# A change to a kernel

A Trainium2 kernel in raw Bass. Each change is traced through the code before it is run; then its result is given, and at the end why.

## The inputs

From the reference program:

~~~python
kernel_name = 'mk_gnn_preln_d2_gnn_r8_59d5f4'
~~~

The reference program's inputs, by name, type and shape:

~~~text
x: float32 [1250, 512]
src: int32 [21250]
dst: int32 [21250]
edge_type_4: int32 [21250]
L0_gnn_wc: float32 [512, 512]
L0_gnn_wn: float32 [512, 512]
L0_gnn_bias: float32 [512]
L1_gnn_self_W: float32 [512, 512]
L1_gnn_self_b: float32 [512]
L1_gnn_rel_W: float32 [4, 512, 512]
L1_gnn_rel_b: float32 [4, 512]
L1_gnn_ln1_w: float32 [512]
L1_gnn_ln1_b: float32 [512]
L1_gnn_W1: float32 [512, 1024]
L1_gnn_b1: float32 [1024]
L1_gnn_W2: float32 [1024, 512]
L1_gnn_b2: float32 [512]
L1_gnn_ln2_w: float32 [512]
L1_gnn_ln2_b: float32 [512]
~~~

## The kernel

This version passes the check below. Parts that the changes do not touch are left out, as marked.

~~~python
import concourse.bass as bass
from concourse import mybir
from contextlib import ExitStack
def build_gnn(nc, x, src, dst, etype, wc, wn, bias0, self_w, self_b, rel_w, rel_b, ln1_w, ln1_b, w1, b1, w2, b2,
              ln2_w, ln2_b, out):
    fp32, fp16, i32 = mybir.dt.float32, mybir.dt.float16, mybir.dt.int32
    ALU, ACT, AX = mybir.AluOpType, mybir.ActivationFunctionType, mybir.AxisListType
    N, D = x.shape
    E = src.shape[0]
    R = rel_w.shape[0]
    F = w1.shape[1]
    P = 128
    EPS = 1e-5
    BR = 125
    NB = N // BR
    KD, KF = D // P, F // P
    EP = 125
    EC = E // EP
# ... lines 19 to 23 left out
    PAIR = 2 * P
    NP = (E + NB * (PAIR - 1)) // PAIR
    T = 2 * NP
    DONE = [NP * (j + 1) // NB for j in range(NB)]
    assert T % 8 == 0 and T % 4 == 0
    RING = 10
    BATCH = 8
    WIDE = 96
    assert NP <= WIDE and 4 * WIDE <= 512
    SORTS = -(-EC // BATCH)
    ONEHOTS = T // BATCH
    REP = 8
# ... lines 36 to 43 left out
    EARLY = 2
    ALPHA_IN = [b - EARLY for b in range(NB)]
# ... lines 46 to 49 left out
    RANK_B = [1, 2, 3, 4, 6, 7, 9, 11, 12]
    KEYS_B = [86, 88]
# ... lines 52 to 58 left out
    LISTS_C = NP + 1
# ... lines 60 to 84 left out
    W2_ORDER = [j for s in range(NP + 40) for j, f in w2_at(s) if f == KF - 1]
    W1_ORDER = [u for s in range(NP + 40) for u in w1_at(s)]
    W1_AT = {u: n for n, u in enumerate(W1_ORDER)}
    W2_AT = {j: n for n, j in enumerate(W2_ORDER)}
    assert W2_ORDER == list(range(NB))
    SPLIT_C = [2, 6, 10, 14]
    NORM_AT = {("h1", j): j for j in range(NB)}
    for s in range(NP + 40):
        for j in slots_at(s, -1):
# ... lines 94 to 103 stand in the diff
        TRU["x1", j] = len(TRU)
    MMU_A, MMU_B, MMU_S, MMU_C = NB, 2 * NB, 2 * NB + NB * R, 2 * NB + NB * (R + 1)
    AHEAD = 3
    SELF_IN = [j - AHEAD for j in range(NB)]
    beta_table = nc.dram_tensor("beta_table", [N, 2 * D], fp16, kind="Internal").ap()
    message_table = nc.dram_tensor("message_table", [N, R * 2 * D], fp16, kind="Internal").ap()
    tables = [beta_table, message_table.rearrange("n (r d) -> (n r) d", r=R)]
    ctx = ExitStack()
    with ctx:
        def sb(name, shape, dt=fp32):
            return ctx.enter_context(nc.sbuf_tensor(name, shape, dt))
        def ps(name, shape, dt=fp32):
            return ctx.enter_context(nc.psum_tensor(name, shape, dt))
        def sem(name):
            return ctx.enter_context(nc.semaphore(name))
        def words(shape, dt):
# ... lines 120 to 122 left out
            return -(-(n * (2 if dt == fp16 else 4)) // 32) * 8
        def zone(name, *uses):
            got, most = [], 0
            for use in uses:
                with ExitStack() as stack:
                    got += [stack.enter_context(nc.sbuf_tensor(n, s, d)) for n, s, d in use]
                most = max(most, sum(words(s, d) for _, s, d in use))
            sb(name, [P, most])
            return got
        CW = D + 2
# ... lines 133 to 139 stand in the diff
        ACC = [ACC0, ACC1]
        def h1T(j, part):
            return ACC0[:, j, :].bitcast(fp16)[:, part * KD * BR:(part + 1) * KD * BR]
        REL_W, wn_raw, wc_raw, WN_P, p2_rep, W1_P, W2_P = zone(
            "zone_weights", [("REL_W", [P, R, 2, KD, D], fp16)],
            [("wn_raw", [P, KD, D], fp32), ("wc_raw", [P, KD, D], fp32), ("WN_P", [P, 2, KD, D], fp16),
             ("p2_rep", [EP, EC, REP], fp16)],
            [("W1_P", [P, 2, KD, F], fp16), ("W2_P", [P, 2, KF, D], fp16)])
        SELF_W, beta_out, bias_raw, xq = zone("zone_self", [("SELF_W", [P, 2, KD, D], fp16)],
                                    [("beta_out", [P, 3, 2 * D], fp16), ("bias_raw", [R + 2, D], fp32)], [("xq", [P, 4, D], fp32)])
        raws = [sb("raw", [P, KD * D]), raw1, raw2]
        h0T, msg_out, GP, gl = zone("zone_h0T", [("h0T", [P, 2, NB, KD * BR], fp16)],
                                    [("msg_out", [P, 2, R, 2 * D], fp16)],
                                    [("GP", [P, 2, 2, KF, 2 * BR], fp16), ("gl", [P, 4, 2 * BR], fp32)])
        WC_P, h1, xT = zone("zone_h1", [("WC_P", [P, 2, KD, D], fp16)],
                                 [("h1", [P, 2, D], fp32)],
# ... lines 156 to 177 stand in the diff
        ln1_sb = sb("ln1_sb", [P, 2, KD])
        junk = sb("junk", [P, KF])
        b1_sum = sb("b1_sum", [P, 1])
        ident = sb("ident", [P, P])
        iota16 = sb("iota16", [P, PAIR], fp16)
        iota_f = sb("iota_f", [P, P])
        index_p = sb("index_p", [P, 1])
        zeros16 = sb("zeros16", [P, 4 * WIDE], fp16)
        ones16 = sb("ones16", [P, P], fp16)
        upper16 = sb("upper16", [P, P], fp16)
        twos = sb("twos", [P, P])
        sel_at = sb("sel_at", [P, 2])
        last = sb("last", [EP, NB + 1], fp16)
        counts16 = sb("counts16", [EP, NB], fp16)
        total_i = sb("total_i", [P, NB], i32)
# ... lines 193 to 199 stand in the diff
        tp = sb("tp", [P, NT])
        bsq = sb("bsq", [R + 2, 1])
        t_f = sb("t_f", [P, NT])
        t_q = sb("t_q", [P, NT], i32)
        s_e = sb("s_e", [P, 2, NT], i32)
        s_i = sb("s_i", [P, 2, NT], i32)
        S = s_i[:, 0, :].bitcast(fp32)
# ... lines 207 to 218 left out
        perm_ps = ps("perm_ps", [P, 512])
        mm = [ps(f"mm{n}", [P, 512]) for n in range(2)]
        tr = ps("tr", [P, 512])
        edges_in = sem("edges_in")
        x_in = [sem(f"x_in{c}") for c in range(2)]
        wn_in, wc_in, bias_in, small_in, ln_in = (sem(n) for n in ("wn_in", "wc_in", "bias_in", "small_in", "ln_in"))
# ... lines 225 to 231 stand in the diff
        sums_made, scales_made = sem("sums_made"), sem("scales_made")
        mean0, var0, pow0, rstd0 = (sem(n) for n in ("mean0", "var0", "pow0", "rstd0"))
        var_ready, rstd_made = sem("var_ready"), sem("rstd_made")
        sums0 = sem("sums0")
# ... lines 236 to 241 left out
        sorted_ = sem("sorted")
        lists_ready, perm_free = sem("lists_ready"), sem("perm_free")
# ... lines 244 to 267 left out
        def _(sp):
            for n, e in enumerate((src, dst, etype)):
                for lo, hi in ((0, 112), (112, EP)):
                    sp.dma_start(edges[lo:hi, n, :], e[lo * EC:hi * EC].rearrange("(p j) -> p j", j=EC)
# ... lines 272 to 307 left out
            for j in range(NB):
                sp.wait_ge(keys_made, 1)
# ... lines 310 to 318 left out
                if j == NB - 2:
                    sp.wait_ge(sorted_, 2)
                    for v, to in ((ln1_w, LN1W), (ln1_b, LN1B), (ln2_w, LN2W), (b2, B2), (ln2_b, LN2B)):
                        sp.dma_start(to[:, :], v.partition_broadcast(P)).then_inc(ln_in, 16)
# ... lines 323 to 325 left out
            for j in range(NB):
                sp.wait_ge(keys_made, 2)
                at = sp.value_load(ids[0:1, 1, j:j + 1], min_val=0, max_val=NB - 1)
                sp.wait_ge(y_ready, j + 1)
                for lo, hi in SPLITS:
                    sp.dma_start(outb[lo:hi, bass.ds(at, 1), :], ob[lo:hi, j % 2, :].unsqueeze(1)
# ... lines 332 to 335 left out
        def _(pool):
# ... lines 337 to 340 left out
                nc.gpsimd.tensor_tensor(rstd[0:BR, s:s + 1], var[0:BR, s:s + 1], minus_half[0:BR, 0:1], ALU.pow
                                        ).then_inc(rstd_made, 1)
            nc.gpsimd.iota(iota_f[:, :], [[1, P]], base=0, channel_multiplier=0, allow_small_or_imprecise_dtypes=True)
            nc.gpsimd.iota(index_p[:, :], [[0, 1]], base=0, channel_multiplier=1, allow_small_or_imprecise_dtypes=True
# ... lines 345 to 350 stand in the diff
            nc.gpsimd.memset(tp[:, :], 0.0).then_inc(consts, 1)
            for c, (a, b) in enumerate(XCUT):
                pool.wait_ge(var0, c + 1)
                nc.gpsimd.tensor_tensor(lnsum[0:BR, 3, a:b], lnsum[0:BR, 2, a:b], minus_half[0:BR, 0:b - a], ALU.pow
                                        ).then_inc(pow0, 1)
            pool.wait_ge(placed, 1)
            for b in range(NB):
                nc.gpsimd.memset(ACC0[0:BR, b, :], 0.0).then_inc(acc_clear, 1)
            for l in range(2):
                pool.wait_ge(lists_ready, l + 1)
# ... lines 361 to 366 left out
                def gather(t):
                    n = l * T + t
# ... lines 369 to 375 left out
                for i in range(NP + (TAIL, 40)[l]):
                    for t in range(2 * (i + LEAD), min(2 * (i + LEAD) + 2, T)):
# ... lines 378 to 384 left out
        def _(act):
            steps = [0]
            def done(ins):
                ins.then_inc(act_step, 1)
                steps[0] += 1
                act.wait_ge(act_step, steps[0])
            def square_sum(of, to):
                return nc.scalar.activation(of, of, ACT.Square, accum_out=to)
            def seg_scales(l, n):
# ... lines 394 to 396 left out
                for c in range(min(BY_ACT[l][n], EC - n * BATCH)):
                    col = n * BATCH + c
                    ins = nc.scalar.activation(paid[0:EP, n % 2, c, 1, :], tileh[0:EP, c, :], ACT.Copy,
                                               scale=pay2[:, l, col:col + 1])
                ins.then_inc(paid_2, 1)
            def reps(l):
                act.wait_ge(reps_wanted, l + 1)
                nc.scalar.copy(p1_rep[:, :, :], p116[:, :].unsqueeze(2).to_broadcast([EP, EC, REP])
# ... lines 405 to 446 left out
            def raw_sum(n, to):
                q = RAWS[n]
                act.wait_ge(raw_in[q], 16 * (RAW_USE[n] + 1))
                square_sum(raws[q][:, :], to).then_inc(raw_free[q], 1)
            for n in range(SORTS):
# ... lines 452 to 471 left out
                if n == SUMS_A[R]:
                    act.wait_ge(raw_free[0], R + 1)
                    act.sem_inc(sums_made, 1)
                if n == SCALE_B + 4:
                    act.wait_ge(scales_made, 2)
                    nc.scalar.activation(BIAS[0:R + 2, :], bias_raw[:, :], ACT.Copy, scale=K[0:R + 2, K_BIAS:K_BIAS + 1]
# ... lines 478 to 483 stand in the diff
                nc.scalar.activation(h1T(j, 0), tr[:, 0:KD * BR], ACT.Copy, scale=HS).then_inc(hT_high, 1)
            for i in range(NP + TAIL):
                if i in SPLIT_B:
                    q = SPLIT_B.index(i)
# ... lines 488 to 493 left out
                            act.wait_ge(beta_stored[s], 32 * len(range(s, NB, 3)))
                    act.wait_ge(raw_in[RAWS[n]], 16 * (RAW_USE[n] + 1))
                    to = REL_W[:, q, 0] if q < R else SELF_W[:, 0]
                    nc.scalar.activation(to, raws[RAWS[n]][:, :].rearrange("p (k n) -> p k n", k=KD), ACT.Copy,
# ... lines 498 to 503 stand in the diff
                    if n == 13:
                        act.wait_ge(raw_free[0], RAW_USE[n] + 1)
                        act.sem_inc(sums_made, 1)
                if i == 22:
                    act.wait_ge(raw_free[1], 1)
                    act.wait_ge(raw_free[2], 1)
                if 22 <= i < 22 + NB:
                    nc.scalar.activation(ACC1[0:BR, i - 22, :], zeros16[0:BR, 0:1].to_broadcast([BR, CW]), ACT.Copy
                                         ).then_inc(acc_clear, 1)
                for j in slots_at(i, LAG):
                    act.wait_ge(rstd_made, j + 1)
                    if j >= 2:
                        act.wait_ge(tr_ready, TRU["h1", j - 2] + 1)
# ... lines 517 to 533 left out
            def self_sum(j):
# ... lines 535 to 539 left out
                act.sem_inc(mm_free, 1)
            for j in range(AHEAD):
                self_sum(j)
            for i in range(NP + 40):
# ... lines 544 to 546 left out
                if i in SPLIT_C:
# ... lines 548 to 554 left out
                    if q < 2:
                        to, k = W1_P[:, 0, 2 * h:2 * h + 2], W1C
                        ins = nc.scalar.activation(to, raw[:, :].rearrange("p (k n) -> p k n", k=2), ACT.Copy,
                                                   scale=S[:, k:k + 1])
                    else:
                        to, k = W2_P[:, 0, 4 * h:4 * h + 4], W2C
                        ins = nc.scalar.activation(to, raw[:, :].rearrange("p (k n) -> p k n", k=4), ACT.Copy,
                                                   scale=S[:, k:k + 1])
                    ins.then_inc(w_high, 1)
                for j in slots_at(i, TRANS + 1):
                    g, a = GROUP_OF[j]
                    act.wait_ge(tr_ready, TRU["x1", j] + 1)
                    if g >= 2 and a == 0:
                        act.wait_ge(mm_ready, MMU_C + W1_AT[g - 2, KF - 1] + 1)
                    nc.scalar.activation(xT[:, g % 2, 0, :, a * BR:(a + 1) * BR],
                                         tr[:, 0:KD * BR].rearrange("p (k n) -> p k n", k=KD), ACT.Copy,
# ... lines 571 to 585 left out
        def _(dve):
            steps = [0]
            def mark(ins):
                ins.then_inc(dve_step, 1)
                steps[0] += 1
                return steps[0]
            def settle():
                dve.wait_ge(dve_step, steps[0])
            def done(ins):
                mark(ins)
                settle()
            V = nc.vector
            def rank_blocks(l):
                seg, other = edges[:, l, :], edges[:, 1 - l, :]
                mark(V.tensor_scalar(ia[:, :], seg, MAGIC, None, ALU.mult))
                V.tensor_scalar(p116[:, :], other, 1.0, None, ALU.add).then_inc(reps_wanted, 1)
                settle()
                done(V.tensor_scalar(ib[:, :], ia[:, :], SHIFT, None, ALU.logical_shift_right))
                done(V.tensor_copy(blk16[:, :], ib[:, :]))
                mark(V.scalar_tensor_tensor(out=segf[:, :], in0=blk16[:, :], scalar=float(-BR), in1=seg, op0=ALU.mult,
                                            op1=ALU.add))
            def rank_masks(l):
                settle()
                for k in range(NB):
                    mark(V.tensor_scalar(mask[l][:, k, :], blk16[:, :], float(k), None, ALU.is_equal))
                if l == 0:
                    done(V.tensor_scalar(pay2[:, l, :], segf[:, :], 1.0, None, ALU.add))
                    mark(V.tensor_copy(p2_rep[:, :, :], pay2[:, l, :].unsqueeze(2).to_broadcast([EP, EC, REP])))
                else:
                    done(V.scalar_tensor_tensor(out=pay2[:, l, :], in0=edges[:, 2, :], scalar=float(1 << TYPE_AT),
                                                in1=segf[:, :], op0=ALU.mult, op1=ALU.add))
                    mark(V.tensor_scalar(pay2[:, l, :], pay2[:, l, :], 1.0, None, ALU.add))
                settle()
            def rank_scan(l):
                done(V.tensor_tensor_scan(seen[l][:, :, :].rearrange("p k j -> p (k j)"),
                                          ones16[0:EP, 0:1].to_broadcast([EP, NB * EC]),
                                          mask[l][:, :, :].rearrange("p k j -> p (k j)"), 0.0, ALU.mult, ALU.add))
                done(V.tensor_copy(last[:, 1:NB + 1], seen[l][:, :, EC - 1]))
                V.tensor_tensor(counts16[:, :], last[:, 1:NB + 1], last[:, 0:NB], ALU.subtract).then_inc(counts_made, 1)
            def rank_order(l):
                dve.wait_ge(tr_ready, TRU[f"rank{l}"] + 1)
                below, total = tr[0:EP, 0:NB], tr[:, NB:2 * NB]
                n, v, at = npairs[:, l, :], order[:, l, :], start[:, l, :]
                done(V.tensor_scalar(total_i[:, :], total, float(PAIR - 1), None, ALU.add))
                done(V.tensor_scalar(total_i[:, :], total_i[:, :], 8, None, ALU.logical_shift_right))
                done(V.tensor_copy(n, total_i[:, :]))
                done(V.scalar_tensor_tensor(out=v, in0=n, scalar=16.0, in1=iota_f[:, 0:NB], op0=ALU.mult, op1=ALU.add))
                others = [P, NB, NB]
                done(V.tensor_tensor(less[:, :, :], v.unsqueeze(1).to_broadcast(others),
                                     v.unsqueeze(2).to_broadcast(others), ALU.is_lt))
                done(V.tensor_tensor(lessn[:, :, :], less[:, :, :], n.unsqueeze(1).to_broadcast(others), ALU.mult))
                done(V.tensor_reduce(at, lessn[:, :, :], AX.X, ALU.add))
                done(V.scalar_tensor_tensor(out=place_at[0:EP, l, :], in0=at[0:EP], scalar=float(PAIR), in1=below,
                                            op0=ALU.mult, op1=ALU.add))
                V.sem_inc(tr_free, 1)
                done(V.scalar_tensor_tensor(out=place_at[0:EP, l, :], in0=place_at[0:EP, l, :], scalar=-1.0,
                                            in1=last[:, 0:NB], op0=ALU.add, op1=ALU.subtract))
            def rank_places(l, ks):
                for k in ks:
                    mark(V.scalar_tensor_tensor(out=place[l][:, k, :], in0=seen[l][:, k, :],
                                                scalar=place_at[0:EP, l, k:k + 1], in1=mask[l][:, k, :], op0=ALU.add,
                                                op1=ALU.mult))
            def rank_sum(l):
                settle()
                p = place[l]
                done(V.tensor_tensor(p[:, 0:5, :], p[:, 0:5, :], p[:, 5:10, :], ALU.add))
                done(V.tensor_tensor(p[:, 5:7, :], p[:, 0:2, :], p[:, 2:4, :], ALU.add))
                done(V.tensor_tensor(p[:, 7, :], p[:, 5, :], p[:, 6, :], ALU.add))
                done(V.tensor_tensor(ia[:, :], p[:, 7, :], p[:, 4, :], ALU.add))
                if l == 0:
                    V.sem_inc(placed, 1)
# ... lines 657 to 672 stand in the diff
                done(V.tensor_tensor(lessn[0:1, :, :], less[0:1, :, :],
                                     iota_f[0:1, 0:NB].unsqueeze(1).to_broadcast([1, NB, NB]), ALU.mult))
                done(V.tensor_reduce(ids_f[:, l, :], lessn[0:1, :, :], AX.X, ALU.add))
                done(V.tensor_copy(ids[:, l, :], ids_f[:, l, :]))
                if l:
                    done(V.tensor_tensor(lessn[0:1, :, :], less[0:1, :, :],
                                         slot[0:1, 0, :].unsqueeze(1).to_broadcast([1, NB, NB]), ALU.mult))
                    done(V.tensor_reduce(ids_f[:, 2, :], lessn[0:1, :, :], AX.X, ALU.add))
                    done(V.tensor_copy(ids[:, 2, :], ids_f[:, 2, :]))
                V.sem_inc(keys_made, 1)
            def sort_onehots(l, n):
                cols = min(BATCH, EC - n * BATCH)
                c = slice(n * BATCH, n * BATCH + cols)
                b = n % 2
                def wide(rep, width):
                    return rep[:, c, :].unsqueeze(2).to_broadcast([EP, cols, width // REP, REP])
                def numbers(width):
                    return iota16[0:EP, 0:width].rearrange("p (a r) -> p a r", r=REP).unsqueeze(1).to_broadcast(
                        [EP, cols, width // REP, REP])
                def made(t):
                    return t.rearrange("p c (a r) -> p c a r", r=REP)
                if n >= 2:
# ... lines 695 to 700 stand in the diff
                    dve.wait_ge(paid_1, l * SORTS + n)
                    if ACT_PAID[l * SORTS + n]:
                        dve.wait_ge(paid_2, ACT_PAID[l * SORTS + n])
                V.tensor_tensor(tiles, numbers(WIDE), wide(tile_rep, WIDE), ALU.is_equal).then_inc(tile_made, 1)
                dve.wait_ge(tile_made, l * SORTS + n + 1)
                a = BY_ACT[l][n]
                if cols > a:
                    V.tensor_tensor(made(paid[0:EP, b, a:cols, 1, :]), tiles[:, a:], wide(p2_rep, WIDE)[:, a:], ALU.mult)
                V.tensor_tensor(made(paid[0:EP, b, 0:cols, 0, :]), tiles, wide(p1_rep, WIDE), ALU.mult
                                ).then_inc(paid_1, 1)
            def sorted_lists():
                by_pair = perm_ps[:, 0:4 * WIDE].rearrange("p (f h w) -> p h w f", f=2, h=2)
                return by_pair[:, 0, 0:NP, :], by_pair[:, 1, 0:NP, :]
            def pairs_of(tiles):
                return tiles.rearrange("p (w f) -> p w f", f=2)
            def lists(l):
                dve.wait_ge(sorted_, l + 1)
                p1, p2 = sorted_lists()
                if l == 0:
                    done(V.tensor_scalar(pairs_of(gidx[:, 0, :]), p1, -1.0, 0.0, ALU.add, ALU.max))
                    V.sem_inc(lists_ready, 1)
                else:
                    done(V.tensor_scalar(pairs_of(pay_i[:, 2, :]), p1, -1.0, 0.0, ALU.add, ALU.max))
                    mark(V.tensor_scalar(pay_i[:, 2, :], pay_i[:, 2, :], R, None, ALU.mult))
                    done(V.tensor_copy(pairs_of(pay_i[:, 0, :]), p2))
                    mark(V.tensor_scalar(pay_i[:, 1, :], pay_i[:, 0, :], TYPE_AT, None, ALU.logical_shift_right))
                    done(V.tensor_scalar(pay_i[:, 0, :], pay_i[:, 0, :], 2 ** TYPE_AT - 1, None, ALU.bitwise_and))
# ... lines 728 to 743 stand in the diff
            key_regs = [dve.alloc_register(f"key{u}") for u in range(4)]
            keys = [None] * 4
            def add_pair(l, i):
                if i % 4 == 0:
                    dve.load(key_regs, key_row[0:1, l, i:i + 4])
                    keys[:] = [dve.snap(r, min_val=0, max_val=NB - 1) for r in key_regs]
                n = l * NP + i
                dve.wait_ge(tile_done, 2 * (n + 1))
                dve.wait_ge(added, n)
                a = ACC[l][0:BR, bass.ds(keys[i % 4], 1), 0:D + 1]
                V.tensor_tensor(a, a, pair[n % 2][0:BR, 0:D + 1].unsqueeze(1), ALU.add).then_inc(added, 1)
# ... lines 755 to 758 left out
            def moments(of, s):
                done(V.bn_stats(stats[0:BR, s, :], of))
                done(V.bn_aggr(mv[0:BR, s, :], stats[0:BR, s, :]))
                mark(V.tensor_scalar(negmu[0:BR, s:s + 1], mv[0:BR, s, 0:1], -1.0, None, ALU.mult))
                V.tensor_scalar(var[0:BR, s:s + 1], mv[0:BR, s, 1:2], EPS, None, ALU.add).then_inc(var_ready, 1)
            def scales(a, b, name):
                dve.wait_ge(tr_ready, TRU[name] + 1)
                w = slice(a, b)
                done(V.tensor_copy(t_f[:, w], tr[:, 32:32 + b - a]))
                V.sem_inc(tr_free, 1)
# ... lines 769 to 771 left out
                done(V.tensor_scalar(t_q[:, w], t_f[:, w].bitcast(i32), 24, None, ALU.logical_shift_right))
                mark(V.tensor_scalar(s_e[:, 0, w], t_q[:, w], -1, 205, ALU.mult, ALU.add))
# ... lines 774 to 780 left out
            V.sem_inc(cleared, 1)
            dve.wait_ge(consts, 2)
            mark(V.tensor_scalar(upper16[:, :], iota_f[:, :], index_p[:, 0:1], None, ALU.is_gt))
            mark(V.tensor_scalar(ident[:, :], iota_f[:, :], index_p[:, 0:1], None, ALU.is_equal))
            done(V.tensor_scalar(sel_at[:, 0:1], index_p[:, :], 32.0, -32.0, ALU.is_ge, ALU.mult))
            done(V.tensor_tensor(sel_at[:, 1:2], sel_at[:, 0:1], index_p[:, :], ALU.add))
            done(V.tensor_scalar(SEL[:, :, :], iota16[:, 0:R + 2].unsqueeze(2).to_broadcast([P, R + 2, BR]),
                                 sel_at[:, 1:2], HS, ALU.is_equal, ALU.mult))
            V.sem_inc(cleared, 1)
# ... lines 790 to 794 left out
            scales(WN, WC, "scale_a")
            done(V.tensor_scalar(const(K_WN), RS[:, WN:WN + 1], 32.0, None, ALU.mult))
            V.sem_inc(scales_made, 1)
# ... lines 798 to 815 left out
            rank_tiles(0)
# ... lines 817 to 826 left out
            def weight_low(n, of, to, high, k):
                dve.wait_ge(w_high, n)
                return V.scalar_tensor_tensor(out=to, in0=of, scalar=S[0:to.shape[0], k:k + 1], in1=high, op0=ALU.mult,
                                              op1=ALU.subtract)
            for n in range(SORTS):
# ... lines 832 to 845 left out
                if n == SCALE_B:
                    dve.wait_ge(sums_made, 2)
                    done(V.tensor_scalar(tp[:, SELF:SELF + 1], tp[:, SELF:SELF + 1], float(KD + 1), None, ALU.add))
                    V.scalar_tensor_tensor(out=tp[0:R + 2, WC:W1C], in0=ident[0:R + 2, 0:R + 2], scalar=bsq[:, :],
                                           in1=tp[0:R + 2, WC:W1C], op0=ALU.mult, op1=ALU.add).then_inc(sums_made, 1)
                if n == SCALE_B + 3:
                    scales(WC, W1C, "scale_b")
                    mark(V.tensor_scalar(const(K_WC), RS[:, WC:WC + 1], 1.0 / HS, None, ALU.mult))
                    done(V.tensor_reduce(const(K_MIN), S[:, REL:SELF], AX.X, ALU.min))
                    mark(V.tensor_scalar(const(K_SELF), RS[:, SELF:SELF + 1], 1.0 / HS, None, ALU.mult))
                    mark(V.tensor_scalar(K[:, K_REL:K_REL + R], RS[:, REL:SELF], const(K_MIN), TO_TABLE, ALU.mult,
                                         ALU.mult))
                    done(V.reciprocal(const(K_MSG), const(K_MIN)))
                    mark(V.tensor_scalar(const(K_MSG), const(K_MSG), 32.0, None, ALU.mult))
                    done(V.tensor_tensor(sq6[:, :], S[0:R + 2, WC:W1C], ident[0:R + 2, 0:R + 2], ALU.mult))
                    done(V.tensor_reduce(K[0:R + 2, K_BIAS:K_BIAS + 1], sq6[:, :], AX.X, ALU.add))
                    V.sem_inc(scales_made, 1)
            def add_alpha(b):
                u = MMU_A + b
                dve.wait_ge(mm_ready, u + 1)
# ... lines 866 to 880 stand in the diff
            for i in range(NP + TAIL):
                if i % 4 == 0 and 4 <= i < NP - 4:
                    onehots(0, i // 4 + 1)
                for b in range(EARLY, NB):
                    if ALPHA_IN[b] + 1 == i:
                        add_alpha(b)
                if i < NP:
                    add_pair(0, i)
                for j in slots_at(i, -1):
# ... lines 890 to 897 left out
                    done(V.scalar_tensor_tensor(out=a.unsqueeze(1), in0=a.unsqueeze(1), scalar=inv[0:BR, j:j + 1],
# ... lines 899 to 902 left out
                    V.tensor_copy(XA[0:BR, at, :], a.unsqueeze(1)).then_inc(x_kept, 1)
                for q in range(R + 1):
                    if SPLIT_B[q] + 1 == i:
                        to = REL_W[:, q] if q < R else SELF_W[:, :]
                        n = 5 + q
                        weight_low(4 + q, raws[RAWS[n]][:, :].rearrange("p (k n) -> p k n", k=KD), to[:, 1],
                                   to[:, 0], REL + q).then_inc(w_low, 1)
                        dve.wait_ge(w_low, 4 + q)
                        V.sem_inc(raw_free[RAWS[n]], 1)
                if i == SELF_PLUS:
                    dve.wait_ge(raw_in[RAWS[5 + R]], 16 * (RAW_USE[5 + R] + 1))
                    for k in range(KD):
                        d = raws[RAWS[5 + R]][:, k * D + k * P:k * D + (k + 1) * P]
                        ins = V.tensor_tensor(d, d, ident[:, :], ALU.add)
                        if k == KD - 1:
                            ins.then_inc(self_plus, 1)
                        else:
                            mark(ins)
                if i == RANK_B[0]:
                    rank_blocks(1)
                if i == RANK_B[1]:
                    rank_masks(1)
                if i == RANK_B[2]:
                    rank_scan(1)
                if i == RANK_B[4]:
                    rank_order(1)
                if i == RANK_B[5]:
                    rank_places(1, range(5))
                if i == RANK_B[6]:
                    rank_places(1, range(5, NB))
                if i == RANK_B[7]:
# ... lines 934 to 945 stand in the diff
                    settle()
                    V.tensor_tensor(tp[:, W1C:W1C + 1], tp[:, W1C:W1C + 1], b1_sum[:, :], ALU.add).then_inc(sums_made, 1)
                if i == SCALE_C:
                    scales(W1C, NT, "scale_c")
                    mark(V.tensor_scalar(const(K_X), S[:, LNW:LNW + 1], 2.0 ** -5, None, ALU.mult))
                    done(V.tensor_tensor(const(K_PRE), RS[:, LNW:LNW + 1], RS[:, W1C:W1C + 1], ALU.mult))
                    mark(V.tensor_scalar(const(K_PRE), const(K_PRE), 2.0 ** 5, None, ALU.mult))
# ... lines 953 to 956 left out
                    V.sem_inc(scales_made, 1)
                for j in slots_at(i, TRANS + 1):
                    dve.wait_ge(hT_high, j + 1)
                    V.scalar_tensor_tensor(out=h1T(j, 1), in0=tr[:, 0:KD * BR], scalar=HS, in1=h1T(j, 0), op0=ALU.mult,
                                           op1=ALU.subtract).then_inc(hT_low, 1)
                    dve.wait_ge(hT_low, j + 1)
                    V.sem_inc(tr_free, 1)
                if i == LISTS_C:
                    lists(1)
                    seg_reps(1)
# ... lines 967 to 969 left out
                for j, m in units_at(i):
# ... lines 971 to 977 left out
                    V.sem_inc(mm_free, 1)
# ... lines 979 to 982 left out
            def second_norm(j):
                dve.wait_ge(w2_ready, j + 1)
                done(V.scalar_tensor_tensor(out=xq[0:BR, j % 4, :], in0=perm_ps[0:BR, :],
                                            scalar=K[0:BR, K_OUT:K_OUT + 1], in1=xq[0:BR, j % 4, :], op0=ALU.mult,
                                            op1=ALU.add))
                V.sem_inc(w2_free, 1)
                v = xq[0:BR, j % 4, :]
                moments(v, 2 + j % 2)
                mark(V.scalar_tensor_tensor(out=v, in0=v, scalar=mv[0:BR, 2 + j % 2, 0:1], in1=LN2W[0:BR, :],
                                            op0=ALU.subtract, op1=ALU.mult))
            def output(j):
# ... lines 994 to 999 left out
                done(V.scalar_tensor_tensor(out=v, in0=v, scalar=rstd[0:BR, 2 + j % 2:3 + j % 2], in1=LN2B[0:BR, :],
                                            op0=ALU.mult, op1=ALU.add))
                V.tensor_tensor(ob[0:BR, j % 2, :].unsqueeze(1), v.unsqueeze(1), XA[0:BR, at, :], ALU.add
                                ).then_inc(y_ready, 1)
            for i in range(NP + 40):
                if i % 4 == 0 and 4 <= i < NP - 4:
# ... lines 1006 to 1013 left out
                if i < NP:
                    add_pair(1, i)
                for j in slots_at(i, -1):
                    dve.wait_ge(added, NP + DONE[j])
# ... lines 1018 to 1025 left out
                    done(V.scalar_tensor_tensor(out=v.unsqueeze(1), in0=ACC1[0:BR, j, 0:D].unsqueeze(1),
# ... lines 1027 to 1029 left out
                    mark(V.scalar_tensor_tensor(out=v, in0=v, scalar=mv[0:BR, j % 2, 0:1], in1=LN1W[0:BR, :],
                                                op0=ALU.subtract, op1=ALU.mult))
                for j in slots_at(i, LAG):
# ... lines 1033 to 1035 left out
                    V.scalar_tensor_tensor(out=v, in0=v, scalar=rstd[0:BR, j % 2:j % 2 + 1], in1=LN1B[0:BR, :],
                                           op0=ALU.mult, op1=ALU.add).then_inc(x1_made, 1)
                for q in range(4):
                    if SPLIT_C[q] + 1 == i:
                        n = 14 + q
                        h = q % 2
                        k, of, col = ((2, W1_P, W1C), (4, W2_P, W2C))[q // 2]
                        weight_low(9 + q, raws[0][:, :].rearrange("p (k n) -> p k n", k=k),
                                   of[:, 1, k * h:k * h + k], of[:, 0, k * h:k * h + k], col).then_inc(w_low, 1)
                        dve.wait_ge(w_low, 9 + q)
                        V.sem_inc(raw_free[0], 1)
                for j in slots_at(i, TRANS + 1):
                    g, a = GROUP_OF[j]
                    dve.wait_ge(xT_high, j + 1)
                    V.scalar_tensor_tensor(out=xT[:, g % 2, 1, :, a * BR:(a + 1) * BR],
                                           in0=tr[:, 0:KD * BR].rearrange("p (k n) -> p k n", k=KD),
# ... lines 1052 to 1054 left out
                    V.sem_inc(tr_free, 1)
                    done(V.tensor_tensor(xq[0:BR, j % 4, :], xq[0:BR, j % 4, :], B2[0:BR, :], ALU.add))
# ... lines 1057 to 1061 left out
        def _(pe):
            def mul(*a, **k):
                return nc.tensor.matmul(*a, **k)
            def tr_bank(name):
                pe.wait_ge(tr_free, TRU[name])
                return tr
# ... lines 1068 to 1071 left out
            def rank_totals(l):
                pe.wait_ge(counts_made, l + 1)
                bank = tr_bank(f"rank{l}")
                mul(bank[0:EP, 0:NB], upper16[0:EP, 0:EP], counts16[:, :], start=True, stop=True)
                mul(bank[:, NB:2 * NB], ones16[0:EP, :], counts16[:, :], start=True, stop=True).then_inc(tr_ready, 1)
            def scale_sums(a, b, name, made):
# ... lines 1078 to 1083 stand in the diff
                pe.wait_ge(paid_1, l * SORTS + n + 1)
                if ACT_PAID[l * SORTS + n + 1]:
                    pe.wait_ge(paid_2, ACT_PAID[l * SORTS + n + 1])
                if n == 0:
                    if l:
                        pe.wait_ge(perm_free, l)
                    whole_bank(True)
                for c in range(min(BATCH, EC - n * BATCH)):
                    col = n * BATCH + c
                    for half in range(2):
                        ins = mul(perm_ps[:, half * 2 * WIDE:(half + 1) * 2 * WIDE],
                                  plain[0:EP, n % 2, c, half * P:(half + 1) * P],
                                  paid[0:EP, n % 2, c, :, :].rearrange("p h t -> p (h t)"), start=False, stop=False)
                if n == SORTS - 1:
                    ins = whole_bank(False)
                ins.then_inc(sorted_ if n == SORTS - 1 else sort_used, 1)
            def three_terms(bank, left, right, ks, first, last_):
                for k in ks:
                    high, low = left(0, k), left(1, k)
                    ins = mul(bank, high, right(0, k), start=(first and k == ks[0]), stop=False)
                    mul(bank, high, right(1, k), start=False, stop=False)
                    ins = mul(bank, low, right(0, k), start=False, stop=(last_ and k == ks[-1]))
# ... lines 1106 to 1112 left out
            scale_sums(WN, WC, "scale_a", 1)
            for n in range(SORTS):
                sort_columns(0, n)
                for b in range(NB):
                    if TR_IN[b] == n:
# ... lines 1118 to 1120 left out
                        for k in range(KD):
                            ins = nc.tensor.transpose(pair[b % 2][:, k * BR:(k + 1) * BR],
                                                      H0[0:BR, b, k * P:(k + 1) * P], ident[0:BR, 0:BR])
# ... lines 1124 to 1131 left out
                if n == SCALE_B + 1:
                    scale_sums(WC, W1C, "scale_b", 3)
            pe.wait_ge(beta_low, NB)
            pe.wait_ge(h0T_low, NB)
            pe.sem_inc(mm_free, NB)
            def gather_pair(l, i):
                n = l * NP + i
# ... lines 1139 to 1141 left out
                bank = pair[n % 2][0:BR, :]
                for half in range(2):
# ... lines 1144 to 1146 left out
                    mul(bank[:, 0:D], ones_of, rows[:, t % RING, 0:D], start=(half == 0), stop=False)
                    mul(bank[:, 0:D], ones_of, rows[:, t % RING, D:2 * D], start=False, stop=(half == 1))
                    mul(bank[:, D:D + 1], ones_of, ones16[:, 0:1], start=(half == 0), stop=(half == 1)
                        ).then_inc(tile_done, 1)
            def alpha(b):
                pe.wait_ge(w_low, 2)
                u = MMU_A + b
                bank = mm_bank(u)[0:BR, :]
                three_terms(bank, of_h0(b), lambda part, k: WC_P[:, part, k, :], range(KD), True, False)
# ... lines 1156 to 1162 stand in the diff
                    gather_pair(0, i)
                for b in range(NB):
                    if ALPHA_IN[b] == i:
                        alpha(b)
                if i == RANK_B[3]:
# ... lines 1168 to 1173 stand in the diff
                    for k in range(KD):
                        ins = nc.tensor.transpose(bank[:, k * BR:(k + 1) * BR], h1[0:BR, j % 2, k * P:(k + 1) * P],
                                                  ident[0:BR, 0:BR])
                    ins.then_inc(tr_ready, 1)
                for j, h in halves_at(i):
# ... lines 1179 to 1182 left out
                    if part == 0:
                        bank = mm_bank(u)
                        if j == 0:
                            pe.wait_ge(w_low, 4 + m)
                    bank = mm[u % 2][0:BR, :]
                    right = lambda part_, k, m=m: REL_W[:, m, part_, k, :]
                    three_terms(bank, of_h1(j), right, [0, 1] if part == 0 else [2, 3], part == 0, False)
                    if part == 1:
                        mul(bank, SEL[:, m + 1, :], BIAS[:, :], start=False, stop=True).then_inc(mm_ready, 1)
                if i - 3 in SORT_OF:
                    sort_columns(1, SORT_OF[i - 3])
            def self_unit(j):
# ... lines 1195 to 1197 left out
                bank = mm_bank(u)[0:BR, :]
                three_terms(bank, of_h1(j), lambda part, k: SELF_W[:, part, k, :], range(KD), True, False)
                mul(bank, SEL[:, R + 1, :], BIAS[:, :], start=False, stop=True).then_inc(mm_ready, 1)
            for j in range(AHEAD):
                self_unit(j)
            for i in range(NP + 40):
                if i < NP:
# ... lines 1205 to 1208 left out
                for j in slots_at(i, TRANS):
                    pe.wait_ge(x1_made, j + 1)
                    bank = tr_bank(("x1", j))
                    for k in range(KD):
                        ins = nc.tensor.transpose(bank[:, k * BR:(k + 1) * BR], xq[0:BR, j % 4, k * P:(k + 1) * P],
                                                  ident[0:BR, 0:BR])
                    ins.then_inc(tr_ready, 1)
                for g, f in w1_at(i):
# ... lines 1217 to 1222 left out
                    bank = mm_bank(u)[:, 0:nodes]
                    for k in range(KD):
                        high, low = (W1_P[:, part, k, f * P:(f + 1) * P] for part in range(2))
                        xh, xl = (xT[:, g % 2, part, k, 0:nodes] for part in range(2))
                        mul(bank, high, xh, start=(k == 0), stop=False)
                        mul(bank, high, xl, start=False, stop=False)
                        ins = mul(bank, low, xh, start=False, stop=(k == KD - 1))
                    ins.then_inc(mm_ready, 1)
                for j, f in w2_at(i):
                    g, a = GROUP_OF[j]
                    if f == 0:
                        if j:
                            pe.wait_ge(w2_free, j)
                        else:
                            pe.wait_ge(perm_free, 2)
# ... lines 1238 to 1241 left out
                    bank = perm_ps[0:BR, :]
# ... lines 1243 to 1266 left out
~~~

## The check

Each version is built for the chip and then run in the instruction-level simulator with its race detector on. The run must end, and the outputs must be finite and agree with the reference within bounds. A version can fail by a data race, a semaphore race, a deadlock, NaN or inf, wrong values, a read of memory that it has not written, or a refusal by the build. The simulator fills memory that was never written with NaN and refuses most reads of bytes that still belong to an earlier tile.

## Change 1, to the kernel above

~~~diff
--- before.py
+++ after.py
@@ -94,10 +94,12 @@
             NORM_AT["x1", j] = len(NORM_AT)
         for j in out_at(s):
             NORM_AT["y", j] = len(NORM_AT)
-    TRU = {"rank0": 0, "scale_a": 1, "scale_b": 2, "rank1": 3}
+    TRU = {"rank0": 0, "scale_a": 1, "scale_b": 2, ("keys", 0): 3, "rank1": 4}
     for s in range(NP + TAIL):
         if s == SCALE_C:
             TRU["scale_c"] = len(TRU)
+        if s == KEYS_B[0] + 1:
+            TRU["keys", 1] = len(TRU)
         for j in slots_at(s, TRANS):
             TRU["h1", j] = len(TRU)
     for j in range(NB):
@@ -133,7 +135,7 @@
         XA = sb("XA", [P, NB, D])
         def rank_scratch(l):
             return [(f"mask{l}", [EP, NB, EC], fp16), (f"seen{l}", [EP, NB, EC], fp16),
-                    (f"place{l}", [EP, NB, EC], fp32), ("reach0", [1, NP, NB], fp16)]
+                    (f"place{l}", [EP, NB, EC], fp32)]
         ACC0, mask0, seen0, place0 = zone("zone_acc0", [("ACC0", [P, NB, CW], fp32)], rank_scratch(0)[:3])
         ACC1, H0, raw1, raw2 = zone("zone_acc1", [("ACC1", [P, NB, CW], fp32)], [("H0", [P, NB, D], fp32)],
                                     [("raw1", [P, KD * D], fp32), ("raw2", [P, KD * D], fp32)])
@@ -156,22 +158,21 @@
                                  [("xT", [P, 2, 2, KD, 2 * BR], fp16)])
         rows = sb("rows", [P, RING, 2 * D], fp16)
         onehot = sb("onehot", [P, 2, BATCH, P], fp16)
-        plain, tileh, paid, LN1W, LN1B, LN2W, B2, LN2B, ob, mask1, seen1, place1, reach0 = zone(
+        plain, tileh, paid, LN1W, LN1B, LN2W, B2, LN2B, ob, mask1, seen1, place1 = zone(
             "zone_sort", [("plain", [P, 2, BATCH, PAIR], fp16), ("tileh", [P, BATCH, WIDE], fp16),
                           ("paid", [P, 2, BATCH, 2, WIDE], fp16)],
             [("LN1W", [P, D], fp32), ("LN1B", [P, D], fp32), ("LN2W", [P, D], fp32), ("B2", [P, D], fp32),
              ("LN2B", [P, D], fp32), ("ob", [P, 2, D], fp32)], rank_scratch(1))
         row_rep, tile_rep, p1_rep = (sb(n, [EP, EC, REP], fp16) for n in ("row_rep", "tile_rep", "p1_rep"))
-        edges, pay_i, reach1 = zone("zone_edges", [("edges", [EP, 3, EC], i32)], [("pay_i", [P, 3, T], i32)],
-                                    [("reach1", [1, NP, NB], fp16)])
+        edges, pay_i = zone("zone_edges", [("edges", [EP, 3, EC], i32)], [("pay_i", [P, 3, T], i32)])
+        reach = sb("reach", [P, NB])
         ia, ib = (sb(n, [EP, EC], i32) for n in ("ia", "ib"))
         segf = sb("segf", [EP, EC])
         pay2 = sb("pay2", [EP, 2, EC])
         blk16, p116 = (sb(n, [EP, EC], fp16) for n in ("blk16", "p116"))
         gidx = sb("gidx", [P, 2, T], i32)
         seg_rep = sb("seg_rep", [P, T, REP], fp16)
-        mask, seen, place, reach = ([a, b] for a, b in (
-            (mask0, mask1), (seen0, seen1), (place0, place1), (reach0, reach1)))
+        mask, seen, place = ([a, b] for a, b in ((mask0, mask1), (seen0, seen1), (place0, place1)))
         BIAS = sb("BIAS", [P, D], fp16)
         SEL = sb("SEL", [P, R + 2, BR], fp16)
         b1_sb = sb("b1_sb", [P, KF])
@@ -193,7 +194,8 @@
         npairs, order, slot, start, place_at, ends = (sb(n, [P, 2, NB]) for n in (
             "npairs", "order", "slot", "start", "place_at", "ends"))
         less, lessn = (sb(n, [P, NB, NB], d) for n, d in (("less", fp16), ("lessn", fp32)))
-        key_f = sb("key_f", [1, NP])
+        key_f = sb("key_f", [NP, 1])
+        iota_1 = sb("iota_1", [P, P], fp16)
         key_row = sb("key_row", [1, 2, NP], i32)
         ids_f = sb("ids_f", [1, 4, NB])
         ids = sb("ids", [1, 4, NB], i32)
@@ -225,7 +227,8 @@
         raw_in, raw_free = ([sem(f"{n}{q}") for q in range(3)] for n in ("raw_in", "raw_free"))
         consts, cleared = sem("consts"), sem("cleared")
         dve_step, act_step = sem("dve_step"), sem("act_step")
-        keys_made, placed = sem("keys_made"), sem("placed")
+        keys_made, placed, keys_found = sem("keys_made"), sem("placed"), sem("keys_found")
+        seg_reps_made, rows_found, rows_copied = sem("seg_reps_made"), sem("rows_found"), sem("rows_copied")
         counts_made = sem("counts_made")
         tr_ready, tr_free = sem("tr_ready"), sem("tr_free")
         mm_ready, mm_free = sem("mm_ready"), sem("mm_free")
@@ -345,6 +348,7 @@
                            ).then_inc(consts, 1)
             nc.gpsimd.iota(iota16[:, :], [[1, PAIR]], base=0, channel_multiplier=0,
                            allow_small_or_imprecise_dtypes=True)
+            nc.gpsimd.iota(iota_1[:, :], [[1, P]], base=1, channel_multiplier=0, allow_small_or_imprecise_dtypes=True)
             nc.gpsimd.memset(ones16[:, :], 1.0)
             nc.gpsimd.memset(twos[:, :], 2.0)
             nc.gpsimd.memset(minus_half[:, :], -0.5)
@@ -478,6 +482,10 @@
                                          ).then_inc(w_high, 1)
                     nc.scalar.activation(WC_P[:, 0], wc_raw[:, :, :], ACT.Copy, scale=S[:, WC:WC + 1]
                                          ).then_inc(w_high, 1)
+            act.wait_ge(sorted_, 1)
+            nc.scalar.copy(seg_rep[:, :, :].rearrange("p (w f) r -> p w f r", f=2),
+                           perm_ps[:, 0:4 * WIDE].rearrange("p (f h w) -> p h w f", f=2, h=2)[:, 1, 0:NP, :]
+                           .unsqueeze(3).to_broadcast([P, NP, 2, REP])).then_inc(seg_reps_made, 1)
             def transposed(j):
                 act.wait_ge(tr_ready, TRU["h1", j] + 1)
                 act.wait_ge(x_kept, j + 1)
@@ -498,6 +506,11 @@
                                          scale=S[:, REL + q:REL + q + 1]).then_inc(w_high, 1)
                 if i == RANK_B[0] + 2:
                     reps(1)
+                if i == RANK_B[8] + 1:
+                    act.wait_ge(rows_found, 1)
+                    for to, of in ((row_rep, ia), (tile_rep, ib)):
+                        nc.scalar.copy(to[:, :, :], of[:, :].unsqueeze(2).to_broadcast([EP, EC, REP])
+                                       ).then_inc(rows_copied, 1)
                 if i in SUMS_C:
                     n = 10 + SUMS_C.index(i)
                     raw_sum(n, lnsum[:, n - 10, 0:1])
@@ -657,16 +670,21 @@
             def rank_rows(l):
                 mark(V.tensor_scalar(ib[:, :], ia[:, :], 8, None, ALU.logical_shift_right))
                 done(V.tensor_scalar(ia[:, :], ia[:, :], PAIR - 1, None, ALU.bitwise_and))
-                mark(V.tensor_copy(row_rep[:, :, :], ia[:, :].unsqueeze(2).to_broadcast([EP, EC, REP])))
+                if l:
+                    V.sem_inc(rows_found, 1)
+                else:
+                    mark(V.tensor_copy(row_rep[:, :, :], ia[:, :].unsqueeze(2).to_broadcast([EP, EC, REP])))
             def rank_tiles(l):
                 done(V.tensor_copy(tile_rep[:, :, :], ib[:, :].unsqueeze(2).to_broadcast([EP, EC, REP])))
             def rank_keys(l):
                 done(V.tensor_reduce(slot[:, l, :], less[:, :, :], AX.X, ALU.add))
                 done(V.tensor_tensor(ends[:, l, :], start[:, l, :], npairs[:, l, :], ALU.add))
-                done(V.tensor_tensor(reach[l][:, :, :], ends[0:1, l, :].unsqueeze(1).to_broadcast([1, NP, NB]),
-                                     iota_f[0:1, 0:NP].unsqueeze(2).to_broadcast([1, NP, NB]), ALU.is_le))
-                done(V.tensor_reduce(key_f[:, :], reach[l][:, :, :], AX.X, ALU.add))
-                done(V.tensor_scalar(key_row[:, l, :], key_f[:, :], float(NB - 1), None, ALU.min))
+                done(V.tensor_scalar(reach[:, :], ends[:, l, :], index_p[:, 0:1], None, ALU.is_le))
+                V.tensor_reduce(key_f[:, :], reach[0:NP, :], AX.X, ALU.add).then_inc(keys_found, 1)
+            def key_rows(l):
+                dve.wait_ge(tr_ready, TRU["keys", l] + 1)
+                done(V.tensor_scalar(key_row[:, l, :], tr[0:1, 0:NP], float(NB - 1), None, ALU.min))
+                V.sem_inc(tr_free, 1)
             def rank_ids(l):
                 done(V.tensor_tensor(less[0:1, :, :], slot[0:1, l, :].unsqueeze(1).to_broadcast([1, NB, NB]),
                                      iota_f[0:1, 0:NB].unsqueeze(2).to_broadcast([1, NB, NB]), ALU.is_equal))
@@ -695,6 +713,7 @@
                     dve.wait_ge(sort_used, l * (SORTS - 1) + n - 1)
                 if n == 0:
                     dve.wait_ge(reps_made, l + 1)
+                    dve.wait_ge(rows_copied, 2 * l)
                 tiles = made(tileh[0:EP, 0:cols, :])
                 V.tensor_tensor(made(plain[0:EP, b, 0:cols, :]), numbers(PAIR), wide(row_rep, PAIR), ALU.is_equal)
                 if l * SORTS + n >= 1:
@@ -728,16 +747,16 @@
                     done(V.tensor_tensor(gidx[:, 1, :], pay_i[:, 2, :], pay_i[:, 1, :], ALU.add))
                     V.sem_inc(lists_ready, 1)
             def seg_reps(l):
-                of = pairs_of(pay_i[:, 0, :]) if l else sorted_lists()[1]
-                done(V.tensor_scalar(seg_rep[:, :, :].rearrange("p (w f) r -> p w f r", f=2),
-                                     of.unsqueeze(3).to_broadcast([P, NP, 2, REP]), -1.0, None, ALU.add))
+                done(V.tensor_copy(seg_rep[:, :, :].rearrange("p (w f) r -> p w f r", f=2),
+                                   pairs_of(pay_i[:, 0, :]).unsqueeze(3).to_broadcast([P, NP, 2, REP])))
+                V.sem_inc(seg_reps_made, 1)
                 V.sem_inc(perm_free, 1)
             def onehots(l, q):
                 n = l * ONEHOTS + q
                 if n >= 2:
                     dve.wait_ge(tile_done, BATCH * (n - 1))
                 V.tensor_tensor(onehot[:, n % 2].rearrange("p c (a r) -> p c a r", r=REP),
-                                iota16[:, 0:P].rearrange("p (a r) -> p a r", r=REP).unsqueeze(1).to_broadcast(
+                                iota_1[:, :].rearrange("p (a r) -> p a r", r=REP).unsqueeze(1).to_broadcast(
                                     [P, BATCH, P // REP, REP]),
                                 seg_rep[:, q * BATCH:(q + 1) * BATCH, :].unsqueeze(2).to_broadcast(
                                     [P, BATCH, P // REP, REP]), ALU.is_equal).then_inc(onehot_made, 1)
@@ -866,15 +885,16 @@
                 V.scalar_tensor_tensor(out=XA[0:BR, b, :], in0=mm[u % 2][0:BR, :], scalar=K[0:BR, K_WC:K_WC + 1],
                                        in1=XA[0:BR, b, :], op0=ALU.mult, op1=ALU.add).then_inc(mm_free, 1)
             weight_low(3, wc_raw[:, :, :], WC_P[:, 1], WC_P[:, 0], WC).then_inc(w_low, 1)
+            rank_keys(0)
             lists(0)
             V.scalar_tensor_tensor(out=BIAS[32:32 + R + 2, :], in0=bias_raw[:, :],
                                    scalar=K[0:R + 2, K_BIAS:K_BIAS + 1], in1=BIAS[0:R + 2, :], op0=ALU.mult,
                                    op1=ALU.subtract).then_inc(w_low, 1)
-            seg_reps(0)
+            rank_ids(0)
+            dve.wait_ge(seg_reps_made, 1)
             onehots(0, 0)
+            key_rows(0)
             add_alpha(0)
-            rank_keys(0)
-            rank_ids(0)
             add_alpha(1)
             onehots(0, 1)
             dve.wait_ge(acc_clear, NB)
@@ -934,12 +954,12 @@
                     rank_sum(1)
                 if i == RANK_B[8]:
                     rank_rows(1)
-                if i == RANK_B[8] + 2:
-                    rank_tiles(1)
                 if i == KEYS_B[0]:
                     rank_keys(1)
                 if i == KEYS_B[1]:
                     rank_ids(1)
+                if i == KEYS_B[0] + 2:
+                    key_rows(1)
                 if i == SCALE_C - 1:
                     dve.wait_ge(sums_made, 4)
                     mark(V.tensor_tensor(tp[:, W1C:W2C + 1], lnsum[:, 0:4:2, 0], lnsum[:, 1:4:2, 0], ALU.add))
@@ -1078,6 +1098,10 @@
                 pe.wait_ge(sums_made, made)
                 bank = tr_bank(name)
                 mul(bank[:, 32:32 + b - a], twos[:, :], tp[:, a:b], start=True, stop=True).then_inc(tr_ready, 1)
+            def keys_across(l):
+                pe.wait_ge(keys_found, l + 1)
+                bank = tr_bank(("keys", l))
+                mul(bank[0:1, 0:NP], key_f[:, :], ident[0:NP, 0:NP], start=True, stop=True).then_inc(tr_ready, 1)
             def whole_bank(first):
                 return mul(perm_ps[:, 0:4 * WIDE], zeros16[:, 0:P], zeros16[:, :], start=first, stop=not first)
             def sort_columns(l, n):
@@ -1156,7 +1180,9 @@
                 if b == 0:
                     pe.wait_ge(w_low, 3)
                 mul(bank, SEL[:, 0, :], BIAS[:, :], start=False, stop=True).then_inc(mm_ready, 1)
-            for b in range(EARLY):
+            alpha(0)
+            keys_across(0)
+            for b in range(1, EARLY):
                 alpha(b)
             for i in range(NP + TAIL):
                 if i < NP:
@@ -1168,6 +1194,8 @@
                     rank_totals(1)
                 if i == SCALE_C:
                     scale_sums(W1C, NT, "scale_c", 5)
+                if i == KEYS_B[0] + 1:
+                    keys_across(1)
                 for j in slots_at(i, TRANS):
                     pe.wait_ge(h1_made, j + 1)
                     bank = tr_bank(("h1", j))
~~~

### Trace

1. The diff, in order.
 - `TRU` gains `("keys", 0)` at 3, moves `rank1` to 4, and adds `"keys", 1` at step `KEYS_B[0] + 1` = 87.
 - The `reach0`/`reach1` buffers leave their zones; `reach` [P, NB] is new.
 - `key_f` becomes [NP, 1]; `iota_1` [P, P] fp16 is new.
 - Semaphores `keys_found`, `seg_reps_made`, `rows_found`, `rows_copied` are new.
 - Pool writes `iota_1` from base 1.
 - ACT copies `seg_rep` out of `perm_ps` for l = 0, and copies `row_rep`/`tile_rep` for l = 1 at step 13.
 - DVE splits the keys into `rank_keys` and `key_rows`, waits on `rows_copied`, and changes `seg_reps` and `onehots`.
 - The DVE prelude is reordered: the call `seg_reps(0)` goes and a wait on `seg_reps_made` takes its place. `rank_tiles(1)` goes and `key_rows(1)` arrives at step 88.
 - PE gains `keys_across`.

2. Order of the `tr` bank. `tr_bank(name)` waits `tr_free >= TRU[name]`. Keys 0 waits for 3 frees (rank0, scale_a, scale_b), and rank1 waits for 4. `key_rows(0)` gives the fourth free with `V.sem_inc(tr_free, 1)` after a `done`. For l = 1, `TRU` puts scale_c first if it falls at the same step, then keys, then h1. The PE loop prints the same order: `scale_sums`, `keys_across(1)`, then the transposes. DVE takes `key_rows(1)` at step 88, before that step's `slots_at(i, TRANS + 1)`, which serves the h1 transposes of step 87. The numbering agrees.

3. Do the new keys compute the same thing? `ends` is [P, 2, NB], built from `npairs` and `start`, whose totals come from an all-ones matmul over 128 output partitions, so every partition holds them. `reach[p, k] = ends[k] <= p`, and `key_f[p]` is the count for pair p. The matmul has `key_f` [NP, 1] stationary and `ident[0:NP, 0:NP]` moving, so its output [1, NP] is the row. NP is at most 96, which fits the partitions and one bank. `keys_found` rides on the reduce, after a `done` on `reach`. The values are right.

4. Is `key_f` overwritten for l = 1 while PE reads it? DVE waited `tr_ready` in `key_rows(0)` long before step 86. That closes it.

5. Could prelude ordering on DVE and PE lock? PE runs `alpha(0)`, which needs `w_low` 3. DVE supplies it with the `BIAS` instruction before its wait on `seg_reps_made`. PE then runs `keys_across(0)`, for which `rank_keys(0)` has already incremented. DVE's `key_rows(0)` follows, then `add_alpha(0)`. No cycle arises here. `rank_ids(0)` overwrites `less` only after `rank_keys(0)` reduced it under `done`, so `slot` is intact.

6. The shifted one-hots. Payload l = 0 is `segf + 1`, and l = 1 masks low bits of `type * 2^TYPE_AT + segf + 1`. Previously the l = 0 copy subtracted 1 and compared with `iota16`; now the raw value is compared with `iota_1` = 1..128. Padding 0 matches nothing. For l = 1 the passing code applied the same -1, so both lists agree. fp16 holds 1..128 exactly. Pool writes `iota_1` before the second `consts` increment, and DVE waits on `consts` 2 early.

7. Rows on ACT. `rank_rows(1)` makes `ib` and `ia` and settles through `done`, then raises `rows_found`. ACT copies both, raising `rows_copied` to 2. `sort_onehots(1, 0)` waits `rows_copied >= 2`, and for l = 0 it waits for 0. No printed line rewrites `ia` or `ib` afterwards. The ordering holds.

8. ACT and DVE on `perm_ps`. ACT waits `sorted_ >= 1` and reads the bank; `lists(0)` on DVE waits for the same value and reads `p1` from the same bank. Nothing orders the two reads. The Trainium skill's PSUM page says that two engines reading one bank and quadrant at once also collide on hardware. Both are reads, so a detector of conflicting memory accesses has no written bytes to name. This stays a possible fault that depends on timing.

9. Waits that went with the removed `seg_reps(0)`. Its last line is `V.sem_inc(perm_free, 1)`. In the passing code, `seg_reps(0)` made `perm_free` 1 and `seg_reps(1)` made it 2. PE consumes exactly these: `if l: pe.wait_ge(perm_free, l)` in `sort_columns(1, 0)` needs 1, and `pe.wait_ge(perm_free, 2)` at the first w2 unit needs 2. Does the replacement increment it? The ACT copy carries only `.then_inc(seg_reps_made, 1)`. The DVE prelude has `rank_ids(0)`, `dve.wait_ge(seg_reps_made, 1)`, `onehots(0, 0)`, `key_rows(0)`, with no increment of `perm_free`. `lists` is printed and gives only `lists_ready`. The one printed increment left is in `seg_reps(1)`.

10. Following that by hand. PE reaches `if i - 3 in SORT_OF: sort_columns(1, ...)`, column block 0, with `perm_free` = 0, and waits for 1. DVE continues: `add_pair(0, i)` needs `tile_done` from PE's `gather_pair` of later steps, and PE is stopped, so DVE stalls within a few steps. Even without that stall, DVE would have to reach step `LISTS_C` = NP + 1, where `lists(1)` comes first and waits `sorted_ >= 2`. That increment comes from `sort_columns(1, SORTS - 1)`, behind the stalled wait. `seg_reps(1)` stands after `lists(1)`, so the only increment depends on the wait it must satisfy. The cycle closes on every schedule.

11. Could a left-out line increment `perm_free`? The passing code's waits of 1 and 2 match the two `seg_reps` calls exactly, and the printed lines show no other source. The second wait needs a total of 2.

12. Weighing. The keys path, the one-hot shift and the ACT row copies close. The shared bank read is possible only. The missing `perm_free` increment is certain: PE should stop at the first column block of the second sort, and ACT, DVE and the gathers should stall behind it. The forecast is a hang.

Verdict before the run: it deadlocks (chance of passing: 4 in 100).

### Result

The version failed with a data race.

~~~text
PsumBankConflict: PSUM bank conflict (core 0): DVE READ(perm_ps) and the earlier Activation READ(perm_ps) both use PSUM bank 4, partitions 0-31, and nothing orders them: the earlier instruction is Activation instruction #136 and engine DVE is only synchronized with Activation instructions through #135.
Prior Instruction I-2654 : ACT TensorCopy wait:S[sorted]>=1 out=[dt.float16@seg_rep_set:[[1472, 128], [1, 1472]]] in=[dt.float32@perm_ps_set+96:[[512, 128], [1, 92], [192, 2], [0, 8]]]  update:S[seg_reps_made]++1
Current Instruction I-3778 : DVE TensorScalarPtr wait:S[sorted]>=1 out=[dt.int32@gidx_set:[[368, 128], [1, 184]]] in=[dt.float32@perm_ps_set:[[512, 128], [1, 92], [192, 2]], -1, 0] op0=AluOpType.add reverse0=False op1=AluOpType.max reverse1=False apply_transpose=False is_tensor_scalar_addr=False is_scalar_tensor_tensor=False is_tensor_tensor_scan=False negate_second_output=False  update:S[dve_step]++1
~~~

## Trying a fix

Step 8 found this: ACT instruction I-2654 (#136) and DVE instruction I-3778 both wait only for `sorted_` 1, then read PSUM bank 4. DVE knows ACT only through #135. The reads need an order; the `perm_free` increment missed in step 9 also needs restoring.

~~~diff
--- before.py
+++ after.py
@@ -483,5 +483,5 @@
                     nc.scalar.activation(WC_P[:, 0], wc_raw[:, :, :], ACT.Copy, scale=S[:, WC:WC + 1]
                                          ).then_inc(w_high, 1)
-            act.wait_ge(sorted_, 1)
+            act.wait_ge(lists_ready, 1)
             nc.scalar.copy(seg_rep[:, :, :].rearrange("p (w f) r -> p w f r", f=2),
                            perm_ps[:, 0:4 * WIDE].rearrange("p (f h w) -> p h w f", f=2, h=2)[:, 1, 0:NP, :]
@@ -893,4 +893,5 @@
             rank_ids(0)
             dve.wait_ge(seg_reps_made, 1)
+            V.sem_inc(perm_free, 1)
             onehots(0, 0)
             key_rows(0)
~~~

`lists_ready` rises after DVE's read completes, so ACT reads second, still behind the sort. DVE raises `perm_free` after ACT's read, so PE rewrites the bank behind both reads, and the count again reaches 1, then 2. No cycle arises: `lists(0)` precedes the wait on `seg_reps_made`. The remaining risk is a hidden fault in the keys path or in the row copies; both traced clean, so a pass is likely. Chance of passing: 88 in 100.

The patched version passed the check.

The run confirms that the two hunks together pass the check; the patched version was not run on a chip. The patch cures the conflict: ACT's copy now starts only after DVE's read in `lists(0)`, so it gives up any overlap of the two, which one bank forbids anyway. The added `perm_free` increment follows from the counts 1 and 2 in the printed waits; no run tested it alone. The change's other parts stay.

## Why change 1 failed

The rule counts bank and quadrant, not bytes: two engines may not both use one unless a wait orders them, reads against reads and disjoint columns included. The message shows that the checker enforces it. Before the change, `seg_reps(0)` made the second read on DVE, behind the `done` in `lists(0)`, so one engine made both.

The results on a chip could be wrong. The Trainium skill's PSUM page reports that overlapping ScalarE and VectorE reads there raise `PSUM_COLLISION` and mostly return wrong data.

The trace in hindsight. Step 8 found the exact pair and cited the collision rule, then assumed that "a detector of conflicting memory accesses has no written bytes to name". The check reports a bank conflict between two reads. Calling it "a possible fault that depends on timing" was also false for the checker, which reports missing order rather than observed overlap.

Steps 9 and 10 found a second fault that the code bears out: no printed line raises `perm_free` for the first list, while `sort_columns(1, 0)` waits for 1. The patched version adds that increment. The hang itself was never run, because the conflict came first: both reads belong to the prelude, whereas the stalled wait comes with the second sort. Step 12 took over step 8's assumption when it wrote that the shared bank read "is possible only", and so forecast the hang instead of the conflict.

To carry over. When an access to a PSUM bank moves to another engine, check that waits order it against every access that another engine makes to that bank and quadrant, reads against reads and disjoint columns included. Check also that the release increment of the moved block is still given, on whichever engine, after the moved access has completed.
